# A change to a kernel

A Trainium2 kernel in raw Bass. Each change is traced through the code before it is run; then its result is given, and at the end why.

## The inputs

From the reference program:

~~~python
kernel_name = 'mk_vit_tower_cls_d1_tok_img768_r4_82a4fe'
~~~

The reference program's inputs, by name, type and shape:

~~~text
x: float32 [128, 3, 64, 64]
cls_tok: float32 [1, 1, 192]
L0_tok_W: float32 [192, 768]
L0_tok_b: float32 [192]
L0_tok_pos: float32 [1, 16, 192]
L0_attn_w_qkv: float32 [576, 192]
L0_attn_w_proj: float32 [192, 192]
L0_attn_b_proj: float32 [192]
L0_ffn_f_know: float32 [128, 192, 128]
L0_ffn_r_know: float32 [128, 128, 192]
L0_ffn_W_fk: float32 [192, 64]
L0_ffn_b_fk: float32 [64]
L0_ffn_W_rk: float32 [192, 64]
L0_ffn_b_rk: float32 [64]
L0_ffn_emb_fk: float32 [128, 64]
L0_ffn_emb_rk: float32 [128, 64]
~~~

## The kernel

This version passes the check below. Parts that the changes do not touch are left out, as marked.

~~~python
import concourse.bass as bass
from concourse import mybir
from contextlib import ExitStack
B, NPOS, D = 128, 17, 192
IMGS = 7
P = IMGS * NPOS
NT = -(-B // IMGS)
KC = 6
HC = D // 2
NH, DH = 12, 16
NN, R, DS, K = 128, 128, 64, 4
BS = 64
NBLK = -(-(NT * P * K // BS + NN) // 8) * 8
ITS = NBLK // 8
ROWS = NBLK * BS
HI = ROWS // 128
MAXB = -(-NT * P // BS)
PARTS = NT - 3
FCOLS = NN * R // PARTS
CI, CM, CO, CU, CE, CB, CT, CP, CN, CG = 0, 128, 247, 375, 503, 505, 505 + NBLK, 505 + NBLK + MAXB, 506 + NBLK + MAXB, 634 + NBLK + MAXB
CR = CG + 96
NC = CR + NT
MAGIC = 1.5 * 2 ** 23
def constants(np):
    c = np.zeros((128, NC), np.float32)
    p = np.arange(128)
    c[:, CI:CI + 128] = np.eye(128)
    c[:, CM:CM + P] = (p[:, None] // NPOS) == (np.arange(P)[None] // NPOS)
    c[:, CO:CO + 128] = p[None]
    c[:, CU:CU + 128] = p[:, None] < p[None]
    c[:, CE] = (p // DH) % 2 == 0
    c[:, CE + 1] = (p // DH) % 2 == 1
    c[:, CB:CB + NBLK] = np.arange(NBLK)[None]
    c[:, CT:CT + MAXB] = BS * np.arange(MAXB)[None]
    c[:, CP] = ROWS + p
    c[:, CN:CN + 128] = p[:, None] <= p[None]
    c[:, CG:CG + 96] = (p[:, None] // DH) == (np.arange(96)[None] // DH)
    c[:, CR:CR + NT] = np.arange(NT)[None] * P + p[:, None]
    return c
def vit_block(nc, xt_d, wt_d, bias_d, wqkv_d, wproj_d, bproj_d, wmid_d, bmid_d, emb_d, f_d, r_d, const_d, out_d):
    f32, bf16, i32, u32 = mybir.dt.float32, mybir.dt.bfloat16, mybir.dt.int32, mybir.dt.uint32
    ALU, ACT, AX = mybir.AluOpType, mybir.ActivationFunctionType, mybir.AxisListType
    ds = bass.ds
    ctx = ExitStack()
    with ctx:
        def sb(name, shape, dt=f32):
            return ctx.enter_context(nc.sbuf_tensor(name, shape, dt))
        def ps(name):
            return ctx.enter_context(nc.psum_tensor(name, [128, 512], f32))
        def sem(name):
            return ctx.enter_context(nc.semaphore(name))
        x2_d = nc.dram_tensor("x2", [NT * P, D], f32, kind="Internal").ap()
        ys_d = nc.dram_tensor("ys", [ROWS, R], f32, kind="Internal").ap()
        h_d = nc.dram_tensor("h", [NT * P, R], f32, kind="Internal").ap()
        zs_d = nc.dram_tensor("zs", [ROWS, D], f32, kind="Internal").ap()
        W = sb("W", [128, NN * 2 * R])
        CST = sb("CST", [128, NC])
        H = sb("H", [P, NT, D])
        X2W = sb("X2W", [128, NT * D])
        X2 = X2W[0:P].rearrange("p (t d) -> p t d", d=D)
        XBT = X2W[:, 0:2048].rearrange("p (g c) -> p g c", g=4)
        M = sb("M", [P, NT, 2 * NN], bf16)
        MPRE = sb("MPRE", [P, NT + 1, 2 * NN], bf16)
        XBW = sb("XBW", [128, 8 * D])
        XB = XBW[:].rearrange("p (g a d) -> p g a d", g=4, a=2)
        HOT_HI = XBW[0:P, 0:8 * HI].rearrange("p (j k n) -> p j k n", j=2, k=K)
        TOPA = sb("TOPA", [P, NT, 2, K])
        IDXF = sb("IDXF", [P, NT, 2 * K])
        ZS = sb("ZS", [P, NT, 2])
        WTS = sb("WTS", [P, NT, 2, K])
        WSUM = sb("WSUM", [P, NT, 2])
        SLOT = sb("SLOT", [P, 2, NT, K])
        LOHI = sb("LOHI", [P, 2, 2, K])
        IDST = sb("IDST", [128, 2, K], i32)
        IDG = sb("IDG", [128, 4, 2], i32)
        TAB = sb("TAB", [128, 2, HI], i32)
        HSTG = sb("HSTG", [P, 2, R])
        G = sb("G", [128, 2, K, D])
        YB = [t[0:BS].rearrange("p (b d) -> p b d", d=D) for t in (G[:].rearrange("p j k d -> p (j k d)"), X2W[:, 2048:2048 + 8 * D])]
        JUNK = sb("JUNK", [P, K, NN], bf16)
        HOT_LO = [t[0:P, 0:2 * K * NN].rearrange("p (j k n) -> p j k n", j=2, k=K) for t in (G[:].rearrange("p j k d -> p (j k d)"), X2W)]
        SQ = sb("SQ", [P, K, NN])
        NB = sb("NB", [128, 2], bf16)
        NBF = sb("NBF", [128, 2])
        NBR = sb("NBR", [128, 2, 128], bf16)
        END = sb("END", [128, 2])
        GE = sb("GE", [128, 2, NBLK], bf16)
        ETF = sb("ETF", [1, 2, NBLK])
        ETAB = sb("ETAB", [1, 2, NBLK], i32)
        UB = sb("UB", [128, 128], bf16)
        UIB = sb("UIB", [128, 128], bf16)
        ONES = sb("ONES", [128, 128], bf16)
        THR = sb("THR", [128, MAXB])
        TICK = sb("TICK", [128, 5])
        used = [NN * R]
        def front(parts, shape, dt=f32):
            n = 1
            for s in shape:
                n *= s
            words = (n + 1) // 2 if dt == bf16 else n
            a = W[0:parts, used[0]:used[0] + words]
            used[0] += words + words % 2
            assert used[0] <= NN * 2 * R
# ... lines 104 to 109 left out
        XT = front(128, [2, KC, P])
        WT = front(128, [KC, D])
        WQKV = front(HC, [2, 3 * D])
        WPROJ = front(HC, [2, D])
        WMID = front(HC, [2, 2 * DS])
        BMID = front(128, [2])
        EMB = front(128, [2 * DS])
        ESQ = front(128, [2 * DS])
        ENS = front(128, [6, 2])
        EBD = front(128, [2 * NN])
        BIASE = front(P, [2, D])
        BPROJ = front(P, [D])
        LNC = front(P, [4])
        Y = front(P, [2, D])
        X2P = front(P, [2, D])
        YT = front(HC, [2, 2, P])
        QK = front(HC, [2, 4, P])
        Q = front(HC, [2, 2, 2, P])
        EX = front(HC, [4, P])
        RX = front(HC, [4, P])
        V32 = front(P, [2, NH, 2 * DH])
        KS = front(HC, [2, IMGS])
        QKS = front(HC, [2, P])
        SM = front(P, [3, 2, 2, P])
        RD = front(HC, [2, P])
        OT = front(HC, [2, 2, P])
        X2T = front(HC, [2, 2, P])
        MID = front(128, [2, P])
        L = front(P, [2, 2 * NN])
        EJ = front(P, [2, NN])
        ST = front(P, [2, 6])
        MV = front(P, [4, 2])
        RS = front(P, [4, 6])
        TOPP = front(P, [2, 2, 8])
        IDXP = front(P, [2, 2, 8], u32)
        IDXS = front(P, [2, 2 * K])
        NM = front(P, [2, 2])
        MP = front(P, [2, NN], bf16)
        ID = CST[:, CI:CI + 128]
        IMASK = CST[0:P, CM:CM + P]
        IOTA = CST[0:P, CO:CO + NN]
        PB = [ps(f"PB{i}") for i in range(8)]
        PE_PROJ, PE_E = PB[0][0:P, 0:D], PB[1][0:P, 0:D]
        PE_YT = PB[3][0:HC, 0:2 * P].rearrange("p (c t) -> p c t", c=2)
        PE_X2T = PB[3][0:HC, 2 * P:4 * P].rearrange("p (c t) -> p c t", c=2)
        PE_QK = PB[2][0:HC, 0:4 * P].rearrange("p (c t) -> p c t", c=4)
        PE_S = [PB[3 + r][0:P, 0:4 * P].rearrange("p (c e t) -> p c e t", c=2, e=2) for r in range(3)]
        PE_V = PB[6][0:P, 0:D]
        PE_O = PB[6][0:HC, 0:2 * P].rearrange("p (c t) -> p c t", c=2)
        PE_DEN = PB[0][0:HC, D:D + 2 * P].rearrange("p (c t) -> p c t", c=2)
        PE_L, PE_MID = PB[7][0:P, 0:2 * NN], PB[7][:, 2 * NN:2 * NN + P]
        names = """met1 met3 metf metr loaded consts_in misc_set eb_sq eb_sum eb_sqrt eb_n1 eb_n2 eb_n3 eb_n4 eb_n5 eb_norm eb_T eb_ready
            x_in0 x_in1 emb_done emb_evac st1 stats1 rs1a rs1b rs1c rs1d rs1e rs1f rstd1 y_ready yT_done yT_evac qk_done act_qk qk_ready
            v_done v_ready s_done s_masked o_done o_rec oT_ready den_done qmask_ready ks_ready qks_ready pick0 pick1 hb_ready proj_done h2_ready st2 stats2
            rs2a rs2b rs2c rs2d rs2e rs2f rstd2 x2_ready x2_kept x2T_done x2T_evac mid_done mid_evac log_done log_evac max_done idx_done
            topk_done idx_kept negmax z_done m_ready mpre_ready
            f_in f_in_upper r_in x2_stored cnt_done nb_cmp nb_ready nbr_ready base_done end_ready ge_ready etab_done etf_ready etab_ready
            w1 w2 w3 w4 w5 w6 weights_ready
            rank_done slot_ready sc1 sc2 sc3 hi_ready lohi_ready lo_sq hot_lo hot_hi hot_used tab_done tab_ready
            gidx_ready gath0 gath1 comb1 comb2 comb3 hstg_ready h_stored0 h_stored1
            g2idx_ready g2a0 g2a1 comb21 comb22 comb23 comb24 out_ready out_stored""".split()
        S = {n: sem(n) for n in names}
        class Stage:
            def __init__(self, n):
                self.idx_ready = sem(f"{n}_idx_ready")
                self.rows_in = [sem(f"{n}_rows_in{i}") for i in range(4)]
                self.rows_T, self.rows_T_evac = sem(f"{n}_rows_T"), sem(f"{n}_rows_T_evac")
                self.mm_done, self.mm_evac = sem(f"{n}_mm_done"), sem(f"{n}_mm_evac")
                self.stored = [sem(f"{n}_stored{i}") for i in range(2)]
        FEAT, REST = Stage("feat"), Stage("rest")
        block = ctx.enter_context(nc.Block())
        def need(eng, s, val):
            if not isinstance(val, int) or val > 0:
                eng.wait_ge(S[s] if isinstance(s, str) else s, val)
        def apart(eng):
            eng.wait_ge(S["consts_in"], 16)
        def tile_loop(eng, body, first, last, head, tail):
            assert (last + 1 - tail - first - head) % 2 == 0 and (first + head) % 2 == 0
            for i in range(first, first + head):
                body(i, i % 2)
            with eng.Fori(0, (last + 1 - tail - first - head) // 2) as u:
                body(u * 2 + (first + head), 0)
                body(u * 2 + (first + head + 1), 1)
            for i in range(last + 1 - tail, last + 1):
                body(i, i % 2)
        def front_loop(eng, body):
            tile_loop(eng, body, 0, NT + 4, 6, 6)
        def on(i, s):
            return not isinstance(i, int) or 0 <= i - s < NT
        def pair_sem(i, j):
            return 8 * (i - j) + 16
        @block.sync
        def _(sp):
            sp.dma_start(CST[:], const_d).then_inc(S["consts_in"], 16)
            for dst, src in ((WT, wt_d), (BIASE, bias_d), (WQKV, wqkv_d), (EMB, emb_d),
                             (BMID[:, 0:1], bmid_d), (WPROJ, wproj_d), (BPROJ, bproj_d), (WMID, wmid_d)):
                sp.dma_start(dst, src).then_inc(S["loaded"], 16)
            def load_x(i, j):
                need(sp, "emb_done", i - 1)
                sp.dma_start(XT[:, j], xt_d[ds(i, 1)].rearrange("a p c t -> (a p) c t")).then_inc(S[f"x_in{j}"], 16)
                if not isinstance(i, int):
                    part = i - 2
                    sp.dma_start(W[0:HC, ds(part * FCOLS, FCOLS)], f_d[:, ds(part * FCOLS, FCOLS)]).then_inc(S["f_in"], 16)
            tile_loop(sp, load_x, 0, NT - 1, 2, 1)
            sp.wait_ge(S["x2_kept"], NT)
            sp.dma_start(x2_d.rearrange("(t p) d -> p t d", p=P), X2).then_inc(S["x2_stored"], 16)
            sp.wait_ge(S["m_ready"], 2 * NT)
            sp.wait_ge(S["z_done"], NT)
# ... lines 218 to 220 left out
            for q in (2, 3):
                sp.dma_start(W[0:HC, q * 8192:(q + 1) * 8192], f_d[:, q * 8192:(q + 1) * 8192]).then_inc(S["f_in_upper"], 16)
            def experts(st, dst, n):
                def step(i, j):
                    need(sp, st.mm_evac, 2 * i + 2)
                    sp.dma_start(dst[ds(i * 8 * BS, 8 * BS)].rearrange("(b p) d -> p b d", p=BS),
                                 YB[j][:, :, 0:n]).then_inc(st.stored[j], 16)
                tile_loop(sp, step, 0, ITS - 1, 2, 2)
            experts(FEAT, ys_d, R)
            sp.wait_ge(FEAT.mm_done, 2 * ITS)
            for q in range(4):
                sp.dma_start(W[:, q * 6144:(q + 1) * 6144], r_d[:, q * 6144:(q + 1) * 6144]).then_inc(S["r_in"], 16)
            def store_h(i, j):
                need(sp, "hstg_ready", i + 1)
                sp.dma_start(h_d[ds(i * P, P)], HSTG[:, j]).then_inc(S[f"h_stored{j}"], 16)
            tile_loop(sp, store_h, 0, NT - 1, 2, 1)
            experts(REST, zs_d, D)
            def store(i, j):
                need(sp, "out_ready", i + 1)
                sp.dma_start(out_d[ds(i, 1)].rearrange("a t d -> (a t) d"),
                             H[:, ds(i, 1)].rearrange("p a d -> p (a d)")).then_inc(S["out_stored"], 16)
            tile_loop(sp, store, 0, NT - 1, 2, 1)
            sp.wait_ge(S["out_stored"], 16 * NT)
        @block.tensor
        def _(pe):
# ... lines 246 to 248 left out
            pe.wait_ge(S["eb_norm"], 1)
            tr(PB[7][:, 0:128], ESQ, ID).then_inc(S["eb_T"], 1)
            def step(i, j):
                a, b, c, d, e, ja, jb, jc, jd, je = i - 1, i - 2, i - 3, i - 4, i - 5, 1 - j, j, 1 - j, j, 1 - j
# ... lines 253 to 302 left out
                if on(i, 2):
                    need(pe, "qmask_ready", b + 1)
                    for r in range(3):
# ... lines 306 to 308 left out
                        for cc in range(2):
                            last = mm(PE_S[r][:, cc], QK[32 * r:32 * r + 32, jb, 2 + cc], Q[32 * r:32 * r + 32, jb, cc], start=True, stop=True)
                        last.then_inc(S["s_done"], 1)
                if on(i, 4):
                    need(pe, "mid_evac", d + 1)
                    if isinstance(d, int) and d == 0:
                        pe.wait_ge(S["eb_ready"], 1)
                    mm(PE_L, MID[:, jd], EBD, start=True, stop=True).then_inc(S["log_done"], 1)
                if on(i, 2):
                    need(pe, "v_ready", a + 1 if on(i, 1) else b + 1)
                    if not on(i, 1):
                        need(pe, "oT_ready", b)
                    for r in range(3):
                        need(pe, "s_masked", 3 * b + r + 1)
                        for cc in range(2):
                            for odd in range(2):
                                last = mm(PE_O[32 * r:32 * r + 32, cc], V32[:, jb, 6 * cc + 2 * r + odd], SM[:, r, cc, odd],
                                          start=(odd == 0), stop=(odd == 1))
                    last.then_inc(S["o_done"], 1)
            front_loop(pe, step)
            pe.wait_ge(S["mpre_ready"], NT)
            pe.wait_ge(S["misc_set"], 1)
            for q in range(2):
                last = mm(PB[0][:, q:q + 1], MPRE[:, NT, q * NN:(q + 1) * NN], ONES[0:P, 0:1], start=True, stop=True)
            last.then_inc(S["cnt_done"], 1)
            pe.wait_ge(S["nbr_ready"], 1)
            mm(PB[0][:, 2:4], UIB[:], NB[:], start=True, stop=True).then_inc(S["base_done"], 1)
            pe.wait_ge(S["ge_ready"], 1)
            for q in range(2):
                last = mm(PB[6 + q][0:1, 0:NBLK], ONES[:, 0:1], GE[:, q], start=True, stop=True)
            last.then_inc(S["etab_done"], 1)
            def rank(q, i, j):
                need(pe, "slot_ready", i - 1 + q * NT)
                o = PB[2 + j][0:P, 0:NN]
                mm(o, NBR[:, q, 0:P], UB[:], start=True, stop=False)
                mm(o, UB[0:P, 0:P], M[:, ds(i, 1), q * NN:(q + 1) * NN].rearrange("p a n -> p (a n)"), start=False, stop=False)
                mm(o, ONES[0:P, 0:P], MPRE[:, ds(i, 1), q * NN:(q + 1) * NN].rearrange("p a n -> p (a n)"),
                   start=False, stop=True).then_inc(S["rank_done"], 1)
            def table(q, i, j):
                need(pe, "hot_lo", i + 1 + q * NT)
                need(pe, "hot_hi", i + 1 + q * NT)
                for k in range(K):
                    last = mm(PB[1][:, 0:HI], HOT_LO[q][:, j, k], HOT_HI[:, j, k], start=isinstance(i, int) and i + k == 0,
                              stop=isinstance(i, int) and i == NT - 1 and k == K - 1)
                last.then_inc(S["hot_used"], 1)
            def tables(q):
                rank(q, 0, 0)
                rank(q, 1, 1)
                def step(i, j):
                    table(q, i, j)
                    if not isinstance(i, int) or i + 2 < NT:
                        rank(q, i + 2, j)
                tile_loop(pe, step, 0, NT - 1, 2, 3)
            tables(0)
            def experts(st, q, na, m, n, wcol):
                def turn(i, j, h):
                    need(pe, st.rows_in[2 * j + h], 16 * (i - j) + 32)
                    need(pe, st.rows_T_evac, 2 * i + h - 3)
                    for a in range(2):
                        for cc in range(na):
                            t = a * na + cc
                            last = tr(PB[2 * j + h][0:m, t * 128:(t + 1) * 128], XB[:, 2 * j + h, a, cc * m:(cc + 1) * m], ID)
                    last.then_inc(st.rows_T, 1)
                def product(i, j, h):
                    _, e = nc.values_load_multi_w_load_instructions(ETAB[0:1, q, ds(i * 8 + 4 * h, 4)], engines=[mybir.EngineType.PE],
                                                                    min_val=0, max_val=(NN - 1) * wcol,
                                                                    skip_runtime_bounds_check_because="ETAB is clamped to the last neuron")
                    need(pe, st.rows_T_evac, 2 * i + h + 1)
                    need(pe, st.mm_evac, 2 * i + h - 1)
                    for b in range(4):
                        o = PB[4 + 2 * h + b // 2][0:BS, (b % 2) * n:(b % 2) * n + n]
                        for cc in range(na):
                            col = ((b // 2) * na + cc) * 128 + (b % 2) * BS
                            last = mm(o, XBT[0:m, 2 * j + h, col:col + BS], W[0:m, ds(e[b] + cc * n, n)], start=(cc == 0), stop=(cc == na - 1))
                    last.then_inc(st.mm_done, 1)
                turn(0, 0, 0)
                def step(i, j):
                    turn(i, j, 1)
                    product(i, j, 0)
                    if not isinstance(i, int) or i + 1 < ITS:
                        turn(i + 1, 1 - j, 0)
                    product(i, j, 1)
                tile_loop(pe, step, 0, ITS - 1, 2, 2)
            pe.wait_ge(S["etab_ready"], 1)
            pe.wait_ge(S["f_in"], 16 * PARTS)
            pe.wait_ge(S["f_in_upper"], 32)
            experts(FEAT, 0, 2, HC, R, 2 * R)
            tables(1)
            pe.wait_ge(S["r_in"], 64)
            experts(REST, 1, 1, 128, D, D)
        @block.scalar
        def _(act):
            A = nc.scalar.activation
# ... lines 402 to 405 left out
            def step(i, j):
                a, b, c, d, e, ja, jb, jc, jd, je = i - 1, i - 2, i - 3, i - 4, i - 5, 1 - j, j, 1 - j, j, 1 - j
                if on(i, 1):
                    need(act, "yT_done", a + 1)
                    need(act, "v_done", a - 1)
                    nc.scalar.copy(YT[:, ja], PE_YT).then_inc(S["yT_evac"], 1)
                if on(i, 5):
                    need(act, "negmax", e + 1)
                    need(act, "z_done", e)
                    for q in range(2):
                        last = A(EJ[:, q], L[:, je, q * NN:(q + 1) * NN], ACT.Exp, bias=NM[:, je, q:q + 1],
                                 accum_out=ZS[:, ds(e, 1), q:q + 1].rearrange("p a q -> p (a q)"))
                    last.then_inc(S["z_done"], 1)
                if on(i, 1):
                    need(act, "qk_done", a + 1)
                    need(act, "qk_ready", a)
                    A(EX, PE_QK, ACT.Exp)
                    A(RX, PE_QK, ACT.Relu).then_inc(S["act_qk"], 1)
                    need(act, "v_done", a + 1)
                    need(act, "o_done", a - 1)
                    if isinstance(a, int) and a == 0:
                        act.wait_ge(S["misc_set"], 1)
                    v32 = V32[:, ja].rearrange("p (h e) d -> p h e d", e=2)
                    v = PE_V.rearrange("p (h e d) -> p h e d", e=2, d=DH)
                    nc.scalar.copy(v32[:, :, 0, 0:DH], v[:, :, 0])
                    nc.scalar.copy(v32[:, :, 1, DH:2 * DH], v[:, :, 1]).then_inc(S["v_ready"], 1)
                if on(i, 4):
                    need(act, "x2T_done", d + 1)
                    need(act, "mid_done", d - 1)
                    nc.scalar.copy(X2T[:, jd], PE_X2T).then_inc(S["x2T_evac"], 1)
                if on(i, 1):
                    need(act, "qk_ready", a + 1)
                    need(act, "s_done", 3 * (a - 1))
                    for odd in range(2):
                        last = A(Q[:, ja, :, odd], QK[:, ja, 0:2], ACT.Copy, scale=CST[0:HC, CE + odd:CE + odd + 1])
                    last.then_inc(S["qmask_ready"], 1)
                if on(i, 4):
                    need(act, "mid_done", d + 1)
                    need(act, "log_done", d - 1)
                    A(MID[:, jd], PE_MID, ACT.Identity, bias=BMID[:, 0:1]).then_inc(S["mid_evac"], 1)
                    need(act, "log_done", d + 1)
                    need(act, "idx_done", d - 1)
                    nc.scalar.copy(L[:, jd], PE_L).then_inc(S["log_evac"], 1)
            front_loop(act, step)
            def tables(q):
                def step(i, j):
                    need(act, "lohi_ready", i + 1 + q * NT)
                    need(act, "hot_lo", i + q * NT)
                    for k in range(K):
                        last = A(SQ[:, k], IOTA, ACT.Square, bias=LOHI[:, j, 1, k:k + 1])
                    last.then_inc(S["lo_sq"], 1)
                    need(act, "lo_sq", i + 1 + q * NT)
                    need(act, "hot_used", i - 1 + q * NT)
                    A(HOT_LO[q][:, j], SQ[:], ACT.Relu, scale=-1.0, bias=1.0).then_inc(S["hot_lo"], 1)
                tile_loop(act, step, 0, NT - 1, 2, 3)
            tables(0)
            act.wait_ge(S["w1"], 1)
            A(WTS[:], WTS[:], ACT.Exp).then_inc(S["w2"], 1)
            def experts(st, q, m, w):
                def stage(i, j, h):
                    nc.scalar.copy(IDG[:, 2 * j + h], TAB[:, q, ds(i * 4 + 2 * h, 2)]).then_inc(st.idx_ready, 1)
                act.wait_ge(S["tab_ready"], q + 1)
                for g in range(4):
                    stage(g // 2, g // 2, g % 2)
                def step(i, j):
                    for h in range(2):
                        need(act, st.rows_T, 2 * i + h + 1)
                        if not isinstance(i, int) or i + 2 < ITS:
                            stage(i + 2, j, h)
                        need(act, st.mm_done, 2 * i + h - 3)
                        nc.scalar.copy(XBT[0:m, 2 * j + h, 0:w], PB[2 * j + h][0:m, 0:w]).then_inc(st.rows_T_evac, 1)
                tile_loop(act, step, 0, ITS - 1, 2, 2)
            experts(FEAT, 0, HC, 512)
# ... lines 479 to 481 left out
        def _(dve):
            V = nc.vector
            V.memset(ONES[:], 1.0)
            V.memset(LNC[:, 0:1], -0.5)
            V.memset(LNC[:, 1:2], 1e-5)
# ... lines 487 to 498 left out
            V.tensor_tensor(BIASE[:, 0], BIASE[:, 0], BIASE[:, 1], ALU.add).then_inc(S["misc_set"], 1)
            V.tensor_tensor(ESQ, EMB, EMB, ALU.mult).then_inc(S["eb_sq"], 1)
            dve.wait_ge(S["eb_sq"], 1)
            V.tensor_reduce(ENS[:, 0], ESQ.rearrange("p (q d) -> p q d", q=2), axis=AX.X, op=ALU.add).then_inc(S["eb_sum"], 1)
# ... lines 503 to 506 left out
            dve.wait_ge(S["eb_n2"], 1)
            V.tensor_tensor(ENS[:, 3], ENS[:, 3], ENS[:, 0], ALU.mult).then_inc(S["eb_n3"], 1)
            dve.wait_ge(S["eb_n3"], 1)
            V.tensor_tensor(ENS[:, 3], ENS[:, 3], ENS[:, 1], ALU.add).then_inc(S["eb_n4"], 1)
            dve.wait_ge(S["eb_n4"], 1)
            V.tensor_scalar(ENS[:, 4], ENS[:, 3], 0.5, 1e-8, ALU.mult, ALU.add).then_inc(S["eb_n5"], 1)
            dve.wait_ge(S["eb_n5"], 1)
            V.reciprocal(ENS[:, 5], ENS[:, 4]).then_inc(S["eb_n5"], 1)
            dve.wait_ge(S["eb_n5"], 2)
            V.tensor_tensor(ESQ.rearrange("p (q d) -> p q d", q=2), EMB.rearrange("p (q d) -> p q d", q=2),
                            ENS[:, 5].rearrange("p (q o) -> p q o", o=1).broadcast_to([128, 2, DS]), ALU.mult).then_inc(S["eb_norm"], 1)
            dve.wait_ge(S["eb_T"], 1)
            V.tensor_copy(EBD[0:DS, 0:NN], PB[7][0:DS, 0:NN])
            V.tensor_copy(EBD[DS:128, NN:2 * NN], PB[7][DS:128, 0:NN]).then_inc(S["eb_ready"], 1)
            dve.wait_ge(S["misc_set"], 1)
            def row(buf, t):
                return buf[:, ds(t, 1)].rearrange("p a d -> p (a d)")
            def pick(e, je, k):
                for q in range(2):
                    m, at = MP[:, q], IDXS[:, je, q * K + k:q * K + k + 1]
                    if k == 0:
                        need(dve, "m_ready", 2 * e)
                        V.tensor_scalar(m, IOTA, at, None, ALU.is_equal).then_inc(S[f"pick{q}"], 1)
                    else:
                        need(dve, f"pick{q}", e * (K - 1) + k)
                        V.scalar_tensor_tensor(row(M, e)[:, q * NN:(q + 1) * NN] if k == K - 1 else m, IOTA, at, m,
                                               ALU.is_equal, ALU.add).then_inc(S[f"pick{q}" if k < K - 1 else "m_ready"], 1)
            def step(i, j):
                a, b, c, d, e, ja, jb, jc, jd, je = i - 1, i - 2, i - 3, i - 4, i - 5, 1 - j, j, 1 - j, j, 1 - j
                if on(i, 1):
                    need(dve, "rstd1", a + 1)
                    need(dve, "yT_done", a - 1)
                    V.tensor_scalar(Y[:, ja], row(H, a), MV[:, ja, 0:1], RS[:, ja, 5:6], ALU.subtract, ALU.mult).then_inc(S["y_ready"], 1)
                if on(i, 4):
                    need(dve, "rstd2", d + 1)
                    need(dve, "x2_kept", d - 1)
                    need(dve, "x2T_done", d - 1)
                    V.tensor_scalar(X2P[:, jd], row(H, d), MV[:, 2 + jd, 0:1], RS[:, 2 + jd, 5:6], ALU.subtract, ALU.mult).then_inc(S["x2_ready"], 1)
                if on(i, 5):
                    apart(dve)
# ... lines 547 to 557 left out
                if on(i, 5):
                    need(dve, "max_done", e + 1)
                    need(dve, "z_done", e - 1)
                    V.tensor_scalar(NM[:, je], TOPP[:, je, :, 0], -1.0, None, ALU.mult).then_inc(S["negmax"], 1)
                    for q in range(2):
                        last = V.max_index(IDXP[:, je, q], TOPP[:, je, q], L[:, je, q * NN:(q + 1) * NN])
# ... lines 564 to 582 left out
                if on(i, 1):
                    need(dve, "act_qk", a + 1)
                    need(dve, "s_done", 3 * (a - 1))
                    V.scalar_tensor_tensor(QK[:, ja], EX, 1.0, RX, ALU.min, ALU.add).then_inc(S["qk_ready"], 1)
                if on(i, 5):
                    need(dve, "topk_done", e + 1)
# ... lines 589 to 597 left out
                if on(i, 1):
                    need(dve, "ks_ready", a + 1)
                    need(dve, "den_done", a)
                    V.tensor_tensor(QKS.rearrange("p c (m t) -> p (c m) t", m=IMGS), QK[:, ja, 0:2].rearrange("p c (m t) -> p (c m) t", m=IMGS),
                                    KS.rearrange("p c (m o) -> p (c m) o", o=1).broadcast_to([HC, 2 * IMGS, NPOS]),
                                    ALU.mult).then_inc(S["qks_ready"], 1)
                if on(i, 0):
                    apart(dve)
# ... lines 606 to 615 left out
                def mask(r):
                    need(dve, "s_done", 3 * b + r + 1)
                    V.tensor_tensor(SM[:, r].rearrange("p c e t -> p (c e) t"), PE_S[r].rearrange("p c e t -> p (c e) t"),
                                    IMASK.rearrange("p (o t) -> p o t", o=1).broadcast_to([P, 4, P]), ALU.mult).then_inc(S["s_masked"], 1)
                if on(i, 2):
                    need(dve, "o_done", b)
# ... lines 622 to 625 left out
                if on(i, 2):
# ... lines 627 to 629 left out
                    need(dve, "proj_done", b - 1)
                    V.tensor_tensor(OT[:, jb], PE_O, RD, ALU.mult).then_inc(S["oT_ready"], 1)
            front_loop(dve, step)
            dve.wait_ge(S["cnt_done"], 1)
            for q in range(2):
                V.tensor_scalar(THR[:], CST[:, CT:CT + MAXB], PB[0][:, q:q + 1], 0.0, ALU.is_lt, ALU.add,
                                accum_out=NBF[:, q:q + 1]).then_inc(S["nb_cmp"], 1)
                dve.wait_ge(S["nb_cmp"], q + 1)
            V.tensor_copy(NB[:], NBF[:]).then_inc(S["nb_ready"], 1)
            for q in range(2):
                last = V.tensor_scalar(NBR[:, q], ONES[:], NBF[:, q:q + 1], float(BS), ALU.mult, ALU.mult)
            last.then_inc(S["nbr_ready"], 1)
            dve.wait_ge(S["base_done"], 1)
            V.tensor_copy(END[:], PB[0][:, 2:4]).then_inc(S["end_ready"], 1)
            dve.wait_ge(S["end_ready"], 1)
            for q in range(2):
                last = V.tensor_scalar(GE[:, q], CST[:, CB:CB + NBLK], END[:, q:q + 1], None, ALU.is_ge)
            last.then_inc(S["ge_ready"], 1)
            def slots(q, i, j):
                need(dve, "rank_done", i + 1 + q * NT)
                for k in range(K):
                    last = V.scalar_tensor_tensor(JUNK[:, k], IOTA, IDXF[:, ds(i, 1), q * K + k:q * K + k + 1].rearrange("p a k -> p (a k)"),
                                                  PB[2 + j][0:P, 0:NN], ALU.is_equal, ALU.mult,
                                                  accum_out=SLOT[:, q, ds(i, 1), k:k + 1].rearrange("p a k -> p (a k)"))
                last.then_inc(S["slot_ready"], 1)
            def split(q, i, j):
                n = i + 1 + q * NT
                at = SLOT[:, q, ds(i, 1)].rearrange("p a k -> p (a k)")
                hi, lo = LOHI[:, j, 0], LOHI[:, j, 1]
                need(dve, "slot_ready", n)
                need(dve, "lo_sq", n - 2)
                V.tensor_scalar(hi, at, 1 / 128, -63.5 / 128, ALU.mult, ALU.add).then_inc(S["sc1"], 1)
                need(dve, "sc1", n)
                V.tensor_scalar(hi, hi, MAGIC, None, ALU.add).then_inc(S["sc2"], 1)
                need(dve, "sc2", n)
                V.tensor_scalar(hi, hi, MAGIC, None, ALU.subtract).then_inc(S["hi_ready"], 1)
                need(dve, "hi_ready", n)
                V.scalar_tensor_tensor(lo, hi, 128.0, at, ALU.mult, ALU.subtract).then_inc(S["lohi_ready"], 1)
            def hot_hi(q, i, j):
                need(dve, "hot_used", i - 1 + q * NT)
                for k in range(K):
                    last = V.tensor_scalar(HOT_HI[:, j, k], CST[0:P, CB:CB + HI], LOHI[:, j, 0, k:k + 1], CST[0:P, ds(CR + i, 1)],
                                           ALU.is_equal, ALU.mult)
                last.then_inc(S["hot_hi"], 1)
            def table(q):
                dve.wait_ge(S["hot_used"], NT * (q + 1))
                V.tensor_copy(TAB[:, q], PB[1][:, 0:HI]).then_inc(S["tab_ready"], 1)
            def tables0(i, j):
                slots(0, i, j)
                split(0, i, j)
                hot_hi(0, i, j)
            tile_loop(dve, tables0, 0, NT - 1, 2, 3)
            table(0)
            dve.wait_ge(S["etab_done"], 1)
            for q in range(2):
                last = V.tensor_scalar(ETF[:, q], PB[6 + q][0:1, 0:NBLK], float(NN - 1), float((2 * R, D)[q]), ALU.min, ALU.mult)
            last.then_inc(S["etf_ready"], 1)
            dve.wait_ge(S["etf_ready"], 1)
            V.tensor_copy(ETAB[:], ETF[:]).then_inc(S["etab_ready"], 1)
            dve.wait_ge(S["z_done"], NT)
            V.tensor_tensor(WTS[:], TOPA[:], TOPA[:, :, :, 0:1].broadcast_to([P, NT, 2, K]), ALU.subtract).then_inc(S["w1"], 1)
            V.reciprocal(ZS[:], ZS[:]).then_inc(S["w3"], 1)
            dve.wait_ge(S["w2"], 1)
            dve.wait_ge(S["w3"], 1)
            def over_k(t):
                return t[:].rearrange("p t (q o) -> p t q o", o=1).broadcast_to([P, NT, 2, K])
            V.tensor_tensor(WTS[:], WTS[:], over_k(ZS), ALU.mult).then_inc(S["w4"], 1)
            dve.wait_ge(S["w4"], 1)
            V.tensor_reduce(WSUM[:], WTS[:], axis=AX.X, op=ALU.add).then_inc(S["w5"], 1)
            dve.wait_ge(S["w5"], 1)
            V.tensor_scalar(WSUM[:], WSUM[:], 1e-8, None, ALU.add).then_inc(S["w5"], 1)
            dve.wait_ge(S["w5"], 2)
            V.reciprocal(WSUM[:], WSUM[:]).then_inc(S["w6"], 1)
            dve.wait_ge(S["w6"], 1)
            V.tensor_tensor(WTS[:], WTS[:], over_k(WSUM), ALU.mult).then_inc(S["weights_ready"], 1)
            def experts(st, n):
                def step(i, j):
                    if not isinstance(i, int) or i >= 2:
                        dve.wait_ge(st.stored[j], 8 * (i - j))
                    for h in range(2):
                        need(dve, st.mm_done, 2 * i + h + 1)
                        for u in range(2):
                            last = V.tensor_copy(YB[j][:, 4 * h + 2 * u:4 * h + 2 * u + 2, 0:n],
                                                 PB[4 + 2 * h + u][0:BS, 0:2 * n].rearrange("p (b n) -> p b n", b=2))
                        last.then_inc(st.mm_evac, 1)
                tile_loop(dve, step, 0, ITS - 1, 2, 2)
            experts(FEAT, R)
            dve.wait_ge(S["weights_ready"], 1)
            def idx1(i, j):
                if not isinstance(i, int) or i >= 2:
                    dve.wait_ge(S[f"gath{j}"], 32 * (i - j))
                V.tensor_copy(IDST[0:P, j], SLOT[:, 0, ds(i, 1)].rearrange("p a k -> p (a k)")).then_inc(S["gidx_ready"], 1)
            def weight(i, q, k):
                return WTS[:, ds(i, 1), q, k:k + 1].rearrange("p a k -> p (a k)")
            def combine1(i, j):
                dve.wait_ge(S[f"gath{j}"], 32 * (i - j) + 64)
                if not isinstance(i, int) or i >= 2:
                    dve.wait_ge(S[f"h_stored{j}"], 8 * (i - j))
                g, h = G[0:P, j], HSTG[:, j]
                V.tensor_scalar(h, g[:, 0, 0:R], weight(i, 0, 0), None, ALU.mult).then_inc(S["comb1"], 1)
                need(dve, "comb1", i + 1)
                V.scalar_tensor_tensor(h, g[:, 1, 0:R], weight(i, 0, 1), h, ALU.mult, ALU.add).then_inc(S["comb2"], 1)
                need(dve, "comb2", i + 1)
                V.scalar_tensor_tensor(h, g[:, 2, 0:R], weight(i, 0, 2), h, ALU.mult, ALU.add).then_inc(S["comb3"], 1)
                need(dve, "comb3", i + 1)
                V.scalar_tensor_tensor(h, g[:, 3, 0:R], weight(i, 0, 3), h, ALU.mult, ALU.add).then_inc(S["hstg_ready"], 1)
            idx1(0, 0)
            idx1(1, 1)
            def middle(i, j):
                slots(1, i, j)
                split(1, i, j)
                hot_hi(1, i, j)
                combine1(i, j)
                if not isinstance(i, int) or i + 2 < NT:
                    idx1(i + 2, j)
            tile_loop(dve, middle, 0, NT - 1, 2, 3)
            table(1)
            experts(REST, D)
            def idx2(i, j):
                if not isinstance(i, int) or i >= 2:
                    dve.wait_ge(S[f"g2a{j}"], 32 * (i - j))
                V.tensor_copy(IDST[0:P, j], SLOT[:, 1, ds(i, 1)].rearrange("p a k -> p (a k)")).then_inc(S["g2idx_ready"], 1)
            def finish(i, j):
                dve.wait_ge(S[f"g2a{j}"], 32 * (i - j) + 64)
                for k in range(K):
                    last = V.scalar_tensor_tensor(row(H, i), G[0:P, j, k], weight(i, 1, k), row(H, i), ALU.mult, ALU.add)
                    if k < K - 1:
                        last.then_inc(S[f"comb2{k + 1}"], 1)
                        need(dve, f"comb2{k + 1}", i + 1)
                last.then_inc(S["out_ready"], 1)
                if not isinstance(i, int) or i + 2 < NT:
                    idx2(i + 2, j)
            idx2(0, 0)
# ... lines 763 to 765 left out
        def _(pool):
            GP = nc.gpsimd
            pool.wait_ge(S["consts_in"], 16)
            pool.wait_ge(S["misc_set"], 1)
            def rstd(m, r, s, t):
                def c(k):
                    return RS[:, r, k:k + 1]
# ... lines 773 to 775 left out
                need(pool, s + "b", t + 1)
                GP.tensor_tensor(c(2), c(1), c(1), ALU.mult).then_inc(S[s + "c"], 1)
                need(pool, s + "c", t + 1)
                GP.tensor_tensor(c(3), c(2), c(0), ALU.mult).then_inc(S[s + "d"], 1)
                need(pool, s + "d", t + 1)
                GP.tensor_tensor(c(4), c(3), LNC[:, 0:1], ALU.mult).then_inc(S[s + "e"], 1)
                need(pool, s + "e", t + 1)
                GP.tensor_tensor(c(3), c(4), LNC[:, 2:3], ALU.add).then_inc(S[s + "f"], 1)
                need(pool, s + "f", t + 1)
                GP.tensor_tensor(c(5), c(3), c(1), ALU.mult).then_inc(S["rstd" + s[2]], 1)
            def step(i, j):
                a, b, c, d, e, ja, jb, jc, jd, je = i - 1, i - 2, i - 3, i - 4, i - 5, 1 - j, j, 1 - j, j, 1 - j
                if on(i, 4):
                    need(pool, "x2_ready", d + 1)
                    GP.tensor_copy(X2[:, ds(d, 1)].rearrange("p a d -> p (a d)"), X2P[:, jd]).then_inc(S["x2_kept"], 1)
                if on(i, 3):
                    need(pool, "stats2", c + 1)
                    need(pool, "x2_ready", c - 1)
                    rstd(2 + jc, 2 + jc, "rs2", c)
                if on(i, 5):
                    need(pool, "topk_done", e + 1)
                    GP.tensor_copy(IDXF[:, ds(e, 1)].rearrange("p a k -> p (a k)"), IDXS[:, je]).then_inc(S["idx_kept"], 1)
                if on(i, 2):
                    need(pool, "y_ready", b + 1)
                    h = H[:, ds(b, 1)].rearrange("p a d -> p (a d)")
                    GP.tensor_tensor(h, h, BPROJ, ALU.add).then_inc(S["hb_ready"], 1)
                if on(i, 0):
                    need(pool, "stats1", i + 1)
                    need(pool, "y_ready", i - 1)
                    rstd(j, j, "rs1", i)
                if on(i, 5):
                    need(pool, "m_ready", 2 * e + 2)
                    need(pool, "mpre_ready", e)
                    GP.tensor_tensor(MPRE[:, ds(e + 1, 1)].rearrange("p a n -> p (a n)"), MPRE[:, ds(e, 1)].rearrange("p a n -> p (a n)"),
                                     M[:, ds(e, 1)].rearrange("p a n -> p (a n)"), ALU.add).then_inc(S["mpre_ready"], 1)
            front_loop(pool, step)
            def meet(site, col, n):
                need(pool, f"met{site}", n)
                GP.tensor_tensor(TICK[:, col:col + 1], TICK[:, 4:5], TICK[:, 4:5], ALU.add).then_inc(S[f"met{site}"], 1)
            def off(ids, j, k):
                return bass.IndirectOffsetOnAxis(ap=ids[:, j, k:k + 1], axis=0)
            def experts(st, site, col, src, n):
                def step(i, j):
                    for h in range(2):
                        need(pool, st.idx_ready, 2 * i + h + 1)
                        need(pool, st.rows_T, 2 * i + h - 3)
                        meet(site, col, 2 * i + h)
                        for a in range(2):
                            pool.indirect_dma_start(out=XB[:, 2 * j + h, a, 0:n], out_offset=None, in_=src, in_offset=off(IDG, 2 * j + h, a),
                                                    bounds_check=NT * P - 1, oob_is_err=False).then_inc(st.rows_in[2 * j + h], 16)
                tile_loop(pool, step, 0, ITS - 1, 2, 2)
            pool.wait_ge(S["x2_stored"], 16)
            experts(FEAT, "f", 0, x2_d, D)
            pool.wait_ge(FEAT.stored[0], 16 * (ITS // 2))
            pool.wait_ge(FEAT.stored[1], 16 * (ITS // 2))
            def gather_y(i, j):
                need(pool, "gidx_ready", i + 1)
                need(pool, "hstg_ready", i - 1)
                meet(1, 1, i)
                for k in range(K):
                    pool.indirect_dma_start(out=G[:, j, k, 0:R], out_offset=None, in_=ys_d, in_offset=off(IDST, j, k),
                                            bounds_check=ROWS - 1, oob_is_err=False).then_inc(S[f"gath{j}"], 16)
# ... lines 838 to 843 left out
            def gather_z(i, j):
                need(pool, "g2idx_ready", i + 1)
                need(pool, "out_ready", i - 1)
                meet(3, 3, i)
                for k in range(K):
                    pool.indirect_dma_start(out=G[:, j, k], out_offset=None, in_=zs_d, in_offset=off(IDST, j, k),
                                            bounds_check=ROWS - 1, oob_is_err=False).then_inc(S[f"g2a{j}"], 16)
            tile_loop(pool, gather_z, 0, NT - 1, 2, 1)
def kernel(x, cls_tok, L0_tok_W, L0_tok_b, L0_tok_pos, L0_attn_w_qkv, L0_attn_w_proj, L0_attn_b_proj, L0_ffn_f_know,
# ... lines 853 to 862 left out
    def halves(w):
        return w.reshape(2, HC, -1).transpose(1, 0, 2)
    bias = np.zeros((IMGS, NPOS, 2, D), np.float32)
# ... lines 866 to 884 left out
    args = [nc.dram_tensor(k, v.shape, mybir.dt.from_np(v.dtype), kind="ExternalInput").ap() for k, v in arrays.items()]
    out = nc.dram_tensor("out", [NT, P, D], mybir.dt.float32, kind="ExternalOutput").ap()
# ... lines 887 to 890 left out
~~~

## The check

Each version is built for the chip and then run in the instruction-level simulator with its race detector on. The run must end, and the outputs must be finite and agree with the reference within bounds. A version can fail by a data race, a semaphore race, a deadlock, NaN or inf, wrong values, a read of memory that it has not written, or a refusal by the build. The simulator fills memory that was never written with NaN and refuses most reads of bytes that still belong to an earlier tile.

## Change 1, to the kernel above

~~~diff
--- before.py
+++ after.py
@@ -18,8 +18,8 @@
 PARTS = NT - 3
 FCOLS = NN * R // PARTS
 CI, CM, CO, CU, CE, CB, CT, CP, CN, CG = 0, 128, 247, 375, 503, 505, 505 + NBLK, 505 + NBLK + MAXB, 506 + NBLK + MAXB, 634 + NBLK + MAXB
-CR = CG + 96
-NC = CR + NT
+CR, CQ = CG + 96, CG + 96 + NT
+NC = CQ + NT
 MAGIC = 1.5 * 2 ** 23
 def constants(np):
     c = np.zeros((128, NC), np.float32)
@@ -36,6 +36,7 @@
     c[:, CN:CN + 128] = p[:, None] <= p[None]
     c[:, CG:CG + 96] = (p[:, None] // DH) == (np.arange(96)[None] // DH)
     c[:, CR:CR + NT] = np.arange(NT)[None] * P + p[:, None]
+    c[:, CQ:CQ + NT] = -c[:, CR:CR + NT]
     return c
 def vit_block(nc, xt_d, wt_d, bias_d, wqkv_d, wproj_d, bproj_d, wmid_d, bmid_d, emb_d, f_d, r_d, const_d, out_d):
     f32, bf16, i32, u32 = mybir.dt.float32, mybir.dt.bfloat16, mybir.dt.int32, mybir.dt.uint32
@@ -77,7 +78,7 @@
         HSTG = sb("HSTG", [P, 2, R])
         G = sb("G", [128, 2, K, D])
         YB = [t[0:BS].rearrange("p (b d) -> p b d", d=D) for t in (G[:].rearrange("p j k d -> p (j k d)"), X2W[:, 2048:2048 + 8 * D])]
-        JUNK = sb("JUNK", [P, K, NN], bf16)
+        JUNK = sb("JUNK", [P, 2, K, NN], bf16)
         HOT_LO = [t[0:P, 0:2 * K * NN].rearrange("p (j k n) -> p j k n", j=2, k=K) for t in (G[:].rearrange("p j k d -> p (j k d)"), X2W)]
         SQ = sb("SQ", [P, K, NN])
         NB = sb("NB", [128, 2], bf16)
@@ -85,7 +86,6 @@
         NBR = sb("NBR", [128, 2, 128], bf16)
         END = sb("END", [128, 2])
         GE = sb("GE", [128, 2, NBLK], bf16)
-        ETF = sb("ETF", [1, 2, NBLK])
         ETAB = sb("ETAB", [1, 2, NBLK], i32)
         UB = sb("UB", [128, 128], bf16)
         UIB = sb("UIB", [128, 128], bf16)
@@ -163,7 +163,7 @@
             v_done v_ready s_done s_masked o_done o_rec oT_ready den_done qmask_ready ks_ready qks_ready pick0 pick1 hb_ready proj_done h2_ready st2 stats2
             rs2a rs2b rs2c rs2d rs2e rs2f rstd2 x2_ready x2_kept x2T_done x2T_evac mid_done mid_evac log_done log_evac max_done idx_done
             topk_done idx_kept negmax z_done m_ready mpre_ready
-            f_in f_in_upper r_in x2_stored cnt_done nb_cmp nb_ready nbr_ready base_done end_ready ge_ready etab_done etf_ready etab_ready
+            f_in f_in_upper r_in x2_stored cnt_done nb_cmp nb_ready nbr_ready base_done end_ready ge_ready etab_done etab_ready
             w1 w2 w3 w4 w5 w6 weights_ready
             rank_done slot_ready sc1 sc2 sc3 hi_ready lohi_ready lo_sq hot_lo hot_hi hot_used tab_done tab_ready
             gidx_ready gath0 gath1 comb1 comb2 comb3 hstg_ready h_stored0 h_stored1
@@ -335,7 +335,7 @@
             mm(PB[0][:, 2:4], UIB[:], NB[:], start=True, stop=True).then_inc(S["base_done"], 1)
             pe.wait_ge(S["ge_ready"], 1)
             for q in range(2):
-                last = mm(PB[6 + q][0:1, 0:NBLK], ONES[:, 0:1], GE[:, q], start=True, stop=True)
+                last = mm(PB[6 + q][0:1, 0:NBLK], UB[:, NN - 1:NN], GE[:, q], start=True, stop=True)
             last.then_inc(S["etab_done"], 1)
             def rank(q, i, j):
                 need(pe, "slot_ready", i - 1 + q * NT)
@@ -447,6 +447,10 @@
                     need(act, "idx_done", d - 1)
                     nc.scalar.copy(L[:, jd], PE_L).then_inc(S["log_evac"], 1)
             front_loop(act, step)
+            act.wait_ge(S["etab_done"], 1)
+            for q in range(2):
+                last = A(ETAB[:, q], PB[6 + q][0:1, 0:NBLK], ACT.Copy, scale=float((2 * R, D)[q]))
+            last.then_inc(S["etab_ready"], 1)
             def tables(q):
                 def step(i, j):
                     need(act, "lohi_ready", i + 1 + q * NT)
@@ -456,7 +460,7 @@
                     last.then_inc(S["lo_sq"], 1)
                     need(act, "lo_sq", i + 1 + q * NT)
                     need(act, "hot_used", i - 1 + q * NT)
-                    A(HOT_LO[q][:, j], SQ[:], ACT.Relu, scale=-1.0, bias=1.0).then_inc(S["hot_lo"], 1)
+                    A(HOT_LO[q][:, j], SQ[:], ACT.Relu, scale=CST[0:P, ds(CQ + i, 1)], bias=CST[0:P, ds(CR + i, 1)]).then_inc(S["hot_lo"], 1)
                 tile_loop(act, step, 0, NT - 1, 2, 3)
             tables(0)
             act.wait_ge(S["w1"], 1)
@@ -647,8 +651,9 @@
             last.then_inc(S["ge_ready"], 1)
             def slots(q, i, j):
                 need(dve, "rank_done", i + 1 + q * NT)
+                need(dve, "slot_ready", i - 1 + q * NT)
                 for k in range(K):
-                    last = V.scalar_tensor_tensor(JUNK[:, k], IOTA, IDXF[:, ds(i, 1), q * K + k:q * K + k + 1].rearrange("p a k -> p (a k)"),
+                    last = V.scalar_tensor_tensor(JUNK[:, j, k], IOTA, IDXF[:, ds(i, 1), q * K + k:q * K + k + 1].rearrange("p a k -> p (a k)"),
                                                   PB[2 + j][0:P, 0:NN], ALU.is_equal, ALU.mult,
                                                   accum_out=SLOT[:, q, ds(i, 1), k:k + 1].rearrange("p a k -> p (a k)"))
                 last.then_inc(S["slot_ready"], 1)
@@ -667,25 +672,19 @@
                 V.scalar_tensor_tensor(lo, hi, 128.0, at, ALU.mult, ALU.subtract).then_inc(S["lohi_ready"], 1)
             def hot_hi(q, i, j):
                 need(dve, "hot_used", i - 1 + q * NT)
-                for k in range(K):
-                    last = V.tensor_scalar(HOT_HI[:, j, k], CST[0:P, CB:CB + HI], LOHI[:, j, 0, k:k + 1], CST[0:P, ds(CR + i, 1)],
-                                           ALU.is_equal, ALU.mult)
-                last.then_inc(S["hot_hi"], 1)
+                V.tensor_tensor(HOT_HI[:, j], CST[0:P, CB:CB + HI].rearrange("p (o n) -> p o n", o=1).broadcast_to([P, K, HI]),
+                                LOHI[:, j, 0].rearrange("p (k o) -> p k o", o=1).broadcast_to([P, K, HI]), ALU.is_equal).then_inc(S["hot_hi"], 1)
             def table(q):
                 dve.wait_ge(S["hot_used"], NT * (q + 1))
                 V.tensor_copy(TAB[:, q], PB[1][:, 0:HI]).then_inc(S["tab_ready"], 1)
             def tables0(i, j):
-                slots(0, i, j)
+                if not isinstance(i, int) or i + 1 < NT:
+                    slots(0, i + 1, 1 - j)
                 split(0, i, j)
                 hot_hi(0, i, j)
+            slots(0, 0, 0)
             tile_loop(dve, tables0, 0, NT - 1, 2, 3)
             table(0)
-            dve.wait_ge(S["etab_done"], 1)
-            for q in range(2):
-                last = V.tensor_scalar(ETF[:, q], PB[6 + q][0:1, 0:NBLK], float(NN - 1), float((2 * R, D)[q]), ALU.min, ALU.mult)
-            last.then_inc(S["etf_ready"], 1)
-            dve.wait_ge(S["etf_ready"], 1)
-            V.tensor_copy(ETAB[:], ETF[:]).then_inc(S["etab_ready"], 1)
             dve.wait_ge(S["z_done"], NT)
             V.tensor_tensor(WTS[:], TOPA[:], TOPA[:, :, :, 0:1].broadcast_to([P, NT, 2, K]), ALU.subtract).then_inc(S["w1"], 1)
             V.reciprocal(ZS[:], ZS[:]).then_inc(S["w3"], 1)
@@ -735,13 +734,15 @@
                 V.scalar_tensor_tensor(h, g[:, 3, 0:R], weight(i, 0, 3), h, ALU.mult, ALU.add).then_inc(S["hstg_ready"], 1)
             idx1(0, 0)
             idx1(1, 1)
+            slots(1, 0, 0)
             def middle(i, j):
-                slots(1, i, j)
-                split(1, i, j)
-                hot_hi(1, i, j)
+                if not isinstance(i, int) or i + 1 < NT:
+                    slots(1, i + 1, 1 - j)
                 combine1(i, j)
                 if not isinstance(i, int) or i + 2 < NT:
                     idx1(i + 2, j)
+                split(1, i, j)
+                hot_hi(1, i, j)
             tile_loop(dve, middle, 0, NT - 1, 2, 3)
             table(1)
             experts(REST, D)
~~~

### Trace

1. The diff, hunk by hunk.
 - Constants: `CQ` gives NT more CST columns holding `-c[:, CR:CR + NT]`.
 - `JUNK` becomes [P, 2, K, NN]. `ETF` and `etf_ready` go.
 - PE etab matmul: stationary `ONES[:, 0:1]` becomes `UB[:, NN - 1:NN]`, banks 6 and 7.
 - ACT: after `front_loop` it waits `etab_done`, writes `ETAB` from banks 6 and 7, and increments `etab_ready`.
 - ACT `HOT_LO`: scale and bias become CST columns CQ+i and CR+i.
 - DVE `slots`: a new wait on `slot_ready`, and `JUNK[:, j, k]`.
 - DVE `hot_hi`: four tensor_scalars become one broadcast tensor_tensor, without the row id.
 - DVE `tables0`/`middle`: `slots` runs one tile ahead. In `middle`, `split` and `hot_hi` move behind `combine1` and `idx1`. The DVE etab block goes.

2. Sizes. NT = 19, P = 119 and NT*P*K = 9044. 9044 // 64 = 141, and 141 + 128 = 269 rounds up to NBLK = 272. ITS = 34, ROWS = 17408, HI = 136. SBUF per partition changes by +76 (CST), +1024 (JUNK) and -2176 (ETF), so it shrinks. `constants` allocates NC columns, the same NC as `CST`, so the new columns arrive with `consts_in`.

3. Does column 127 of UB replace the clamp? The UB write is left out. The rank matmul `mm(o, NBR[:, q, 0:P], UB[:])` needs UB[n, m] = (n < m), which is the CU constant. Column 127 is then 1 for n = 0..126 and 0 for n = 127. GE[n, b] = (b >= END[n]), and END is an inclusive prefix sum of nonnegative counts, hence nondecreasing in n. A full count of c <= 127 comes from the first c experts, all inside 0..126. A full count of 128 becomes 127. The result equals min(count, 127). Shapes are K=128, M=1, N=272 in one bank, both operands bf16.

4. Is UB written before this read? PE has waited `misc_set` and `ge_ready`. The latter is incremented by DVE after all its setup. If another engine writes UB, that line is unseen, but the rank matmuls read UB at the same point of the PE stream with no further wait for tiles 0 and 1.

5. ACT etab. `A(ETAB[:, q], PB[6 + q][0:1, 0:NBLK], ACT.Copy, scale=...)`: fp32 PSUM source, int32 SBUF destination, [1, 272] both sides. ScalarE may read PSUM. Values reach 127*256 = 32512 and 127*192 = 24384, whole numbers exact in fp32 and equal to `max_val` in `product`. The `etab_done` increment sits on the second matmul, and matmuls complete in program order per the Trainium skill's tensor engine page. The second ACTIVATE carries `etab_ready`; ScalarE's queue is strict FIFO.

6. Who touches banks 6 and 7 next? FEAT `product` writes banks 4..7, after `pe.wait_ge(S["etab_ready"], 1)`. Between lie rank (banks 2, 3) and table (bank 1), so no bank meets the ACT read. Front uses of banks 6 and 7 precede the etab matmuls under unchanged waits.

7. Can the new ACT wait deadlock? PE reaches `etab_done` through `cnt_done`, `nbr_ready`, `base_done` and `ge_ready`. DVE feeds those after its front loop without waiting on later ACT work. DVE's next need, slots(0,0,0), is rank 0, which PE issues without ACT. No cycle forms.

8. The removed DVE block took its `etab_done` wait with it. DVE's next writes into shared places are `YB` in FEAT, each behind `mm_done`. PE issues those products only after `etab_ready`. The DVE reads of bank 0 are covered by `ge_ready`. Nothing else leaned on the lost wait.

9. HOT_LO arithmetic. SQ = (n + 128*hi - at)^2: 0 on the match and an integer >= 1 elsewhere. With r = i*119 + p, the result is relu(r - r*SQ): r on the match, and r*(1-SQ) <= 0 gives 0 elsewhere. The largest magnitude, about 2260*16129 = 36.5 million, exceeds 2^24, but rounding cannot turn a negative into a positive. Row 0 gives 0 everywhere, which is its id. The scalar engine page describes one fma with [128,1] pointer operands for scale and bias, so this is the value computed.

10. HOT_HI is now a bare one-hot, so the product puts r in exactly one factor, as before with the sides swapped. HOT_LO and HOT_HI are both views of f32 tensors, so r up to 2260 is not rounded to bf16 in storage. Unfilled slots stay 0.

11. Operands of the new tensor_tensor: [P, 4, 136] on all three. CB..CB+136 holds 0..135 inside 272 columns. Both inputs start at partition 0, so the two-quadrant warning does not apply. `hi` was written by the third op of `split`, and `need(dve, "hi_ready", n)` precedes this read. One increment per tile keeps PE's `hot_hi` target i+1+q*NT. PE's read of the same HOT_HI[:, j] from tile i-2 is closed by `hot_used` >= i-1+q*NT.

12. ACT scale and bias with a loop variable: `CST[0:P, ds(CQ + i, 1)]`. DVE used the same CST slice form with `CR + i`, and ACT already uses dynamic slices for `accum_out` and TAB. The Trainium skill does not say that a register-held scale address is barred. CST is already loaded when ACT reads IOTA for Square in the same tile.

13. Pipelining, q=0. slots(0) needs rank_done 1. Trip 0: slots(1) needs rank_done 2, and rank(1) has target slot_ready 0, hence free. split(0) waits slot_ready 1. Middle trip i=8: slots(9) needs rank_done 10. rank(9) follows table(7), which needs hot_lo and hot_hi at 8, both from trip 7. rank(9) itself needs slot_ready 8, given by slots(7). hot_hi(8) needs hot_used 7, given by table(6). Trip 18 skips slots. The Fori covers 2..15 and the tail 16..18, so slots runs 0..18 once each.

14. Bank and JUNK parity. slots(i+1, 1-j) reads bank 2+(1-j), where rank(i+1) wrote. rank(i+2) overwrites bank 2+j only after slot_ready i+1, thus after slots(i). JUNK[:, 1-j] was last written by slots(i-1), and the new wait at i+1 is slot_ready >= i, which covers it. At the pass change, slots(1,0,0) reuses half 0 from tile 18 with a wait of only 18. Is tile 18 finished? split(0,18) already waited slot_ready 19, which closes it.

15. Is `slot_ready` still unambiguous when it runs ahead? Every increment comes from DVE's in-order queue, so reaching i+1+q*NT means tile i is written. Within a pass, LOHI[:, j] reuse is guarded by `lo_sq` n-2 for ACT; its hot_hi reader at i-2 is earlier in DVE order and has been followed by waited DVE operations.

16. `middle` reordered. combine1(i) waits `gath` and `h_stored`, fed by pool and SP. Pool needs `gidx_ready` and `hstg_ready` i-1, and SP needs `hstg_ready`; neither needs split(1, i). idx1(i+2) waits 32*(i+2-j), already met in combine1. PE waits for later hot_lo and hot_hi, but slots(1, i+1) precedes them and needs rank(i+1), issued after table(i-1), fed by trip i-1. No cycle. HOT_LO[1] over XBT starts after `lohi_ready` NT+1, still behind all FEAT `mm_done` waits. HOT_HI over XBW is likewise behind those products, hence behind the transposes.

17. Forecast. No fault was found in the places printed. The riskiest new access is ACT's read of banks 6 and 7 into `ETAB`, closed by `act.wait_ge(S["etab_done"], 1)` and PE's `etab_ready` wait. The remaining doubt is the builder's handling of loop-dependent scale and bias on ACT. A pass is expected.

Verdict before the run: it passes the check (chance of passing: 88 in 100).

### Result

The version passed the check.

## Why change 1 passed

A near version failed with a data race:

~~~text
RaceCondition: Single-core race (core 0)
WRITE(JUNK) without proper synchronization with prior op WRITE(JUNK) which is DVE instruction #628, but this WRITE is only synchronized with DVE instructions through #627.
[cut]
~~~

From that version to this one:

~~~diff
--- before.py
+++ after.py
@@ -79,5 +79,5 @@
         G = sb("G", [128, 2, K, D])
         YB = [t[0:BS].rearrange("p (b d) -> p b d", d=D) for t in (G[:].rearrange("p j k d -> p (j k d)"), X2W[:, 2048:2048 + 8 * D])]
-        JUNK = sb("JUNK", [P, K, NN], bf16)
+        JUNK = sb("JUNK", [P, 2, K, NN], bf16)
         HOT_LO = [t[0:P, 0:2 * K * NN].rearrange("p (j k n) -> p j k n", j=2, k=K) for t in (G[:].rearrange("p j k d -> p (j k d)"), X2W)]
         SQ = sb("SQ", [P, K, NN])
@@ -652,6 +652,7 @@
             def slots(q, i, j):
                 need(dve, "rank_done", i + 1 + q * NT)
+                need(dve, "slot_ready", i - 1 + q * NT)
                 for k in range(K):
-                    last = V.scalar_tensor_tensor(JUNK[:, k], IOTA, IDXF[:, ds(i, 1), q * K + k:q * K + k + 1].rearrange("p a k -> p (a k)"),
+                    last = V.scalar_tensor_tensor(JUNK[:, j, k], IOTA, IDXF[:, ds(i, 1), q * K + k:q * K + k + 1].rearrange("p a k -> p (a k)"),
                                                   PB[2 + j][0:P, 0:NN], ALU.is_equal, ALU.mult,
                                                   accum_out=SLOT[:, q, ds(i, 1), k:k + 1].rearrange("p a k -> p (a k)"))
~~~

The riskiest place is `slots` running one tile ahead. In the passing kernel before the change, `split(q, i, j)` stood between two `slots` calls, and its `need(dve, "slot_ready", n)` ordered all `JUNK` writes of tile i before those of tile i+1. Now `slots(0, i + 1, 1 - j)` comes before `split(0, i, j)`. Apart from the new `slot_ready` line, which asks only for i, it waits only for `rank_done`, and at i = 0 rank(i+1) needs just `slot_ready` i, which does not prove slots(i).

The near version kept one `JUNK`. Its message fits the first pair: #627 is likely the second `GE` write, which carries `ge_ready` to PE and returns through `rank_done`. #628 is then likely the first write of `slots(0, 0, 0)`, which `slots(0, 1, 1)` overwrites unordered.

`JUNK[:, j, k]` removes that pair, because adjacent tiles use different halves. A half returns after two tiles, and `need(dve, "slot_ready", i - 1 + q * NT)` asks for exactly that older tile. By the code, `rank` and the earlier `split` already imply this wait, so the two halves appear decisive; halves without the wait were not run. At the pass change, `split(0, 18, 0)` has waited for 19.

The deciding rule comes from the message: program order on DVE does not synchronize two writes to the same bytes. The Trainium skill agrees in part, giving a measured same-engine read-after-write hazard.

The trace in hindsight. The forecast was right. Step 14 decided it: slots(i+1) writes half 1-j, last written by slots(i-1), and the wait for i covers it; its check of the pass change (19 against 18) also holds. It did not name the adjacent pair slots(i), slots(i+1), which the second half separates.

Step 8 is false in "DVE's next writes into shared places are `YB` in FEAT". The next is `WTS`, which ACT also rewrites with Exp; `w1` and `w2` order that pair, so its conclusion stands.

Steps 3 and 4 rested on left-out setup lines. The pass settles step 12's doubt for this build and simulator only; a chip run was not run.

To carry over. When a stage is moved one tile ahead on the same engine, check even its throwaway outputs: find which semaphore wait used to separate consecutive writes, and whether the new order still waits for the last writer of those bytes.
